# A change to a kernel

A Trainium2 kernel in raw Bass. Each change is traced through the code before it is run; then its result is given, and at the end why.

## The inputs

The reference program's inputs, by name, type and shape:

~~~text
x: float32 [4, 512, 512]
ctx_512: float32 [4, 512, 128]
mask_SxS2_bk1: bool [512, 512]
mask_BxS2_bf0: bool [4, 512]
g_xattn: float32 [1]
g_ffn: float32 [1]
L0_xattn_Wq: float32 [128, 128]
L0_xattn_bq: float32 [128]
L0_xattn_Wk: float32 [128, 128]
L0_xattn_bk: float32 [128]
L0_ffn_Wg: float32 [8, 512]
L0_ffn_W1: float32 [8, 256, 512]
L0_ffn_W2: float32 [8, 512, 256]
L0_ffn_W3: float32 [8, 256, 512]
L0_ffn_bias: float32 [8]
~~~

## The kernel

This version passes the check below. Parts that the changes do not touch are left out, as marked.

~~~python
from contextlib import ExitStack
import concourse.bass as bass
from concourse import mybir
F32 = mybir.dt.float32
F32R = mybir.dt.float32r
BF16 = mybir.dt.bfloat16
U8 = mybir.dt.uint8
ALU = mybir.AluOpType
ACT = mybir.ActivationFunctionType
AX_X = mybir.AxisListType.X
ds = bass.ds
P = 128
EPS = 1e-5
TOP_K = 2
MASKED = -1e30
LOWEST = -1e29
def flamingo_gated_block(nc, x, ctx_t, wqk_t, bqk, gains_bias, attn_mask, key_mask, wg_t, experts, out):
    B, S, D = x.shape
    E = experts.shape[0]
    KC = D // P
    NT = S // P
    PIECES = experts.shape[2]
    FC = PIECES // 3
    PARTS = 3
# ... lines 25 to 27 left out
    SCALING = float(P) ** -0.5
    assert (B, S, D, E, FC) == (4, 512, 512, 8, 2)
    with ExitStack() as ctx:
# ... lines 31 to 34 left out
        def sem(name):
            return ctx.enter_context(nc.semaphore(name))
        acc = sb("acc", [P, B * NT * D])
        xt_hi = sb("xt_hi", [P, B * GRP], F32R)
        xt_lo = sb("xt_lo", [P, B * GRP], F32R)
        w_hi = sb("w_hi", [P, 2, PIECES, D], F32R)
        w_lo = sb("w_lo", [P, 2, PIECES, D], F32R)
        w_raw = sb("w_raw", [P, PIECES, D])
        g_hi = sb("g_hi", [P, 2, FC, S], F32R)
        g_lo = sb("g_lo", [P, 2, FC, S], F32R)
        th = sb("th", [P, FC, S])
        gate = sb("gate", [P, FC, S])
        ctx_sb = sb("ctx_sb", [P, S])
        wqk_sb = sb("wqk_sb", [P, 2 * P])
        bqk_sb = sb("bqk_sb", [P, 2])
        q_sb = sb("q_sb", [P, S])
        k_sb = sb("k_sb", [P, S])
        attn_neg = sb("attn_neg", [P, NT, S], BF16)
        key_u8 = sb("key_u8", [P, B * S], U8)
        key_neg = sb("key_neg", [P, S], BF16)
        neg = sb("neg", [P, 2, S], BF16)
        prob = sb("prob", [P, 2, S])
        xn = sb("xn", [P, D])
        xt_f32 = sb("xt_f32", [P, KC, P])
        ident = sb("ident", [P, P])
        attn_u8 = gate[:, 0, :].bitcast(U8).rearrange("p (t s) -> p t s", t=NT)
        bn1 = sb("bn1", [P, NT, 6])
        mv1 = sb("mv1", [P, NT, 2])
        ve1 = sb("ve1", [P, NT])
        rstd1 = sb("rstd1", [P, NT])
        rs1 = sb("rs1", [P, NT])
        zmax = sb("zmax", [P, NT])
        nbias = sb("nbias", [P, NT])
        psum_row = sb("psum_row", [P, NT])
        rden = sb("rden", [P, NT])
        rgain = sb("rgain", [P, NT])
# ... lines 71 to 76 left out
        minus_half = sb("minus_half", [P, NT])
        gb_sb = sb("gb_sb", [P, 2 + E])
        tg = sb("tg", [P, 2])
        half_gain = sb("half_gain", [P, 1])
        wg_sb = sb("wg_sb", [P, KC, E])
        lg = sb("lg", [P, NT, E])
        lt = sb("lt", [P, NT, E])
        sig = sb("sig", [P, NT, E])
        sc = sb("sc", [P, NT, E])
        before = sb("before", [P, E, E], BF16)
        above = sb("above", [P, NT, E, E], BF16)
        ties = sb("ties", [P, NT, E, E], BF16)
        rank = sb("rank", [P, NT, E])
        picked = sb("picked", [P, NT, E])
        wsum = sb("wsum", [P, NT])
        wrec = sb("wrec", [P, NT])
        wts = sb("wts", [P, B * NT * E])
        ps_h = [[psum(f"ps_h{m}_{c}") for c in range(FC)] for m in (1, 3)]
        ps_o = [psum(f"ps_o{i}") for i in range(2)]
        ps_s = psum("ps_s")
        ps_t = psum("ps_t")
# ... lines 98 to 104 stand in the diff
        s_ctx_in = sem("s_ctx_in")
        s_x_in = sem("s_x_in")
        s_w_in = [sem(f"s_w_in{part}") for part in range(PARTS)]
        s_out = sem("s_out")
        s_zero = sem("s_zero")
        s_ident = sem("s_ident")
        s_half = sem("s_half")
        s_attn_neg = sem("s_attn_neg")
        s_neg = sem("s_neg")
        s_rstd1 = sem("s_rstd1")
# ... lines 115 to 117 left out
        s_xlo = sem("s_xlo")
        s_glo = sem("s_glo")
        s_whi = sem("s_whi")
        s_wlo = sem("s_wlo")
        s_proj = sem("s_proj")
# ... lines 123 to 128 stand in the diff
        s_tg = sem("s_tg")
        s_qk = sem("s_qk")
        s_exp = sem("s_exp")
        s_sq = sem("s_sq")
        s_xn = sem("s_xn")
        s_xt32 = sem("s_xt32")
        s_xhi = sem("s_xhi")
# ... lines 136 to 138 left out
        s_bn1 = sem("s_bn1")
        s_mv1 = sem("s_mv1")
        s_ve1 = sem("s_ve1")
        s_rs1 = sem("s_rs1")
# ... lines 143 to 145 left out
        s_rden = sem("s_rden")
        s_rgain = sem("s_rgain")
        s_x1 = sem("s_x1")
        s_nmean = sem("s_nmean")
        s_key_neg = sem("s_key_neg")
        s_lg = sem("s_lg")
# ... lines 152 to 166 stand in the diff
        def _(sp):
            def load_ctx(b):
                sp.dma_start(ctx_sb[:], ctx_t[ds(b, 1)].rearrange("a p n -> p (a n)")).then_inc(s_ctx_in, 16)
            def load_x(b):
                sp.dma_start(acc[:, ds(b * (NT * D), NT * D)].rearrange("p (t n) -> p t n", t=NT),
                             x[ds(b, 1)].rearrange("a (t p) n -> p (a t) n", p=P)).then_inc(s_x_in, 16)
            def load_w(e, part):
                a, z = 2 * part, 2 * part + 2
                sp.dma_start(w_raw[:, a:z, :], experts[ds(e, 1), :, a:z, :].rearrange("a p m n -> p (a m) n")).then_inc(
# ... lines 176 to 183 stand in the diff
                    sp.dma_start(key_u8[:], key_mask.partition_broadcast(P)).then_inc(s_masks_in, 16)
                    sp.dma_start(attn_u8, attn_mask.rearrange("(t p) n -> p t n", p=P)).then_inc(s_masks_in, 16)
            load_w(0, 0)
            load_w(0, 1)
            sp.dma_start(wg_sb[:], wg_t).then_inc(s_wg_in, 16)
            load_w(0, 2)
            load_x(1)
            sp.wait_ge(s_proj, 2)
# ... lines 192 to 209 stand in the diff
                             acc[:, ds(tile * D, D)]).then_inc(s_out, 16)
            with sp.Fori(0, B) as g:
                for t in range(NT):
                    sp.wait_ge(s_acc, (g + B * (E - 1)) * NT + t + 1)
                    store_tile(g * NT + t, t)
            sp.wait_ge(s_out, 16 * B * NT)
        @block.gpsimd
        def _(pool):
            def wait_apart(done, value):
                pool.wait_ge(done, value)
                if not isinstance(value, int):
                    pool.sem_inc(s_apart_pool, 1)
# ... lines 222 to 233 stand in the diff
                wait_apart(s_sq, tile + 1)
                pool.tensor_scalar(ve2[:, col], sqsum2[:, col], 1.0 / D, EPS, ALU.mult, ALU.add).then_inc(s_ve2, 1)
                pool.wait_ge(s_ve2, tile + 1)
                pool.tensor_tensor(rstd2[:, col], ve2[:, col], minus_half[:, col], ALU.pow).then_inc(s_rstd2, 1)
                pool.wait_ge(s_rstd2, tile + 1)
                pool.tensor_tensor(shift2[:, col], rstd2[:, col], nmean2[:, col], ALU.mult).then_inc(s_shift2, 1)
            def split_x_lo(b, t):
                tile = b * NT + t
                pool.wait_ge(s_xhi, tile + 1)
# ... lines 243 to 256 stand in the diff
                a, z = 2 * part, 2 * part + 2
                wait_apart(s_w_in[part], 16 * (e + 1))
                pool.tensor_copy(w_hi[:, slot, a:z, :], w_raw[:, a:z, :]).then_inc(s_whi, 1)
                split_w_lo(e, slot, part)
            pool.memset(ident[:], 0.0).then_inc(s_zero, 1)
            pool.memset(before[:], 1.0).then_inc(s_zero, 1)
            pool.memset(minus_half[:], -0.5).then_inc(s_half, 1)
            pool.wait_ge(s_zero, 2)
            pool.affine_select(out=ident[:], in_=ident[:], compare_op=ALU.not_equal, fill=1.0, base=0,
                               pattern=[[-1, P]], channel_multiplier=1).then_inc(s_ident, 1)
# ... lines 267 to 278 stand in the diff
            rstd_second(0, 1)
            split_x_lo(0, 0)
            rstd_second(0, 2)
# ... lines 282 to 306 stand in the diff
            def pair(b):
                masks(b + 1, 0)
                rstd_first(b + 1)
                masks(b + 1, 1)
                masks(b + 1, 2)
                rstd_second(b + 1, 0)
                split_g_lo(2 * b, 0, 0)
                masks(b + 1, 3)
                rstd_second(b + 1, 1)
                split_g_lo(2 * b, 0, 1)
                split_x_lo(b + 1, 0)
                split_x_lo(b + 1, 1)
                rstd_second(b + 1, 2)
                split_g_lo(2 * b + 1, 1, 0)
                split_x_lo(b + 1, 2)
                rstd_second(b + 1, 3)
                split_g_lo(2 * b + 1, 1, 1)
                split_x_lo(b + 1, 3)
            with pool.Fori(1, B - 1) as b:
# ... lines 326 to 329 left out
            pool.wait_ge(s_h3, FC * (n + 1))
# ... lines 331 to 335 left out
            split_w(2, 0, 2)
            def expert(e, slot, loads_next):
                for g in range(B):
                    n = B * e + g
                    if loads_next and g > 0:
                        if g == 1:
                            wait_apart(s_o, NT * B * e)
                        split_w(e + 1, 1 - slot, g - 1)
                    split_g_lo(n, g % 2, 0)
                    split_g_lo(n, g % 2, 1)
            with pool.Fori(1, E // 2 - 1) as p:
                for slot in range(2):
                    expert(2 * p + slot, slot, True)
            expert(E - 2, 0, True)
            expert(E - 1, 1, False)
        @block.scalar
        def _(act):
            def wait_apart(done, value):
                act.wait_ge(done, value)
                if not isinstance(value, int):
                    act.sem_inc(s_apart_act, 1)
            def project(b, i, bank=ps_s):
                act.wait_ge(s_proj, 2 * b + i + 1)
                act.activation((q_sb, k_sb)[i][:], bank[:], ACT.Identity,
# ... lines 360 to 371 stand in the diff
                if not (isinstance(tile, int) and tile < 1):
                    act.wait_ge(s_xpose, tile)
# ... lines 374 to 389 stand in the diff
            def hidden_tanh(n, c):
                k = n * FC + c
                act.wait_ge(s_h1, k + 1)
                if not (isinstance(k, int) and k < FC):
                    act.wait_ge(s_gate, k - FC + 1)
                act.activation(th[:, c, :], ps_h[0][c][:], ACT.Tanh, scale=0.5).then_inc(s_th, 1)
            def split_g_hi(n, par, c):
                k = n * FC + c
                act.wait_ge(s_prod, k + 1)
                if not (isinstance(n, int) and n < 2):
                    act.wait_ge(s_o, NT * (n - 1))
                act.copy(g_hi[:, par, c, :], gate[:, c, :]).then_inc(s_ghi, 1)
            def split_w_hi(slot, part):
# ... lines 403 to 449 stand in the diff
            normed(1, 2)
            exponentials(1, 3)
            split_g_hi(1, 1, 0)
            hidden_tanh(1, 1)
            squares(1, 3)
            split_g_hi(1, 1, 1)
            transposed(1, 2)
            normed(1, 3)
            transposed(1, 3)
            def pair(b):
# ... lines 460 to 462 left out
                project(b + 1, 1, ps_t)
                hidden_tanh(n, 0)
                exponentials(b + 1, 0)
                split_g_hi(n, 0, 0)
                squares(b + 1, 0)
                exponentials(b + 1, 1)
                normed(b + 1, 0)
                hidden_tanh(n, 1)
                squares(b + 1, 1)
                split_g_hi(n, 0, 1)
# ... lines 473 to 485 left out
                split_g_hi(n + 1, 1, 1)
                transposed(b + 1, 3)
            with act.Fori(1, B - 1) as b:
                pair(b)
            router_tanh(B - 1)
            def hidden(n, par):
                hidden_tanh(n, 0)
                split_g_hi(n, par, 0)
                hidden_tanh(n, 1)
                split_g_hi(n, par, 1)
            with act.Fori(B - 1, B * E // 2) as u:
                hidden(2 * u, 0)
                hidden(2 * u + 1, 1)
        @block.vector
        def _(dve):
            def wait_apart(done, value):
                dve.wait_ge(done, value)
                if not isinstance(value, int):
                    dve.sem_inc(s_apart_dve, 1)
            def key_mask_row(b):
                if isinstance(b, int) and b < 1:
                    dve.wait_ge(s_masks_in, 32)
                else:
                    dve.wait_ge(s_neg, NT * b)
# ... lines 510 to 573 stand in the diff
                    dve.wait_ge(s_lt, b)
                dve.tensor_copy(lg[:, t, :], bank[:, 0:E]).then_inc(s_lg, 1)
            def router(b):
                step = [0]
# ... lines 578 to 581 left out
                full = [P, NT, E, E]
                dve.wait_ge(s_lt, b + 1)
                done(dve.tensor_scalar(sig[:], lt[:], 0.5, 0.5, ALU.mult, ALU.add))
                gate_bias = gb_sb[:, 2:2 + E].unsqueeze(1).to_broadcast([P, NT, E])
                done(dve.tensor_tensor(sc[:], sig[:], gate_bias, ALU.add))
# ... lines 587 to 590 left out
                done(dve.tensor_tensor(ties[:], ties[:], before[:].unsqueeze(1).to_broadcast(full), ALU.mult))
                done(dve.tensor_tensor(above[:], above[:], ties[:], ALU.add))
                done(dve.tensor_reduce(rank[:], above[:], AX_X, ALU.add))
                done(dve.scalar_tensor_tensor(out=picked[:], in0=rank[:], scalar=float(TOP_K), in1=sig[:],
                                              op0=ALU.is_lt, op1=ALU.mult))
                done(dve.tensor_reduce(wsum[:], picked[:], AX_X, ALU.add))
                done(dve.reciprocal(wrec[:], wsum[:]))
                dve.scalar_tensor_tensor(out=wts[:, ds(b * (NT * E), NT * E)].rearrange("p (t e) -> p t e", t=NT),
                                         in0=picked[:], scalar=half_gain[:],
                                         in1=wrec[:].unsqueeze(2).to_broadcast([P, NT, E]),
                                         op0=ALU.mult, op1=ALU.mult).then_inc(s_wts, 1)
            def gated(n, c):
                k = n * FC + c
                dve.wait_ge(s_th, k + 1)
                if not (isinstance(k, int) and k < FC):
                    dve.wait_ge(s_glo, k - FC + 1)
                dve.scalar_tensor_tensor(out=gate[:, c, :], in0=th[:, c, :], scalar=1.0, in1=ps_h[0][c][:],
                                         op0=ALU.add, op1=ALU.mult).then_inc(s_gate, 1)
            def times_h3(n, c):
                k = n * FC + c
                dve.wait_ge(s_h3, k + 1)
                dve.wait_ge(s_gate, k + 1)
                dve.tensor_tensor(gate[:, c, :], gate[:, c, :], ps_h[1][c][:], ALU.mult).then_inc(s_prod, 1)
            def add_output(n, e, g, t):
                dve.wait_ge(s_o, n * NT + t + 1)
                row = acc[:, ds((g * NT + t) * D, D)]
# ... lines 617 to 647 stand in the diff
            residual(1, 1)
            times_h3(0, 0)
            gated(0, 1)
            scores(1, 2)
            times_h3(0, 1)
            residual(1, 2)
            logits(1, 0)
            gated(1, 0)
            scores(1, 3)
            times_h3(1, 0)
            residual(1, 3)
# ... lines 659 to 669 left out
            def pair(b):
                n = 2 * b
                key_mask_row(b + 1)
                first_stats(b + 1)
                gated(n, 0)
                masked_scores(b + 1, 0)
                first_scale(b + 1)
                bias(b + 1, 0)
# ... lines 678 to 723 left out
            for t in range(NT):
                add_output(LAST, E - 1, B - 1, t)
        @block.tensor
        def _(pe):
            def project(b, i, bank=ps_s):
                pe.wait_ge(s_ctx_in, 16 * (b + 1))
                if i == 0 and not (isinstance(b, int) and b == 0):
                    pe.wait_ge(s_z, NT * b)
                pe.matmul(bank[:], wqk_sb[:, i * P:(i + 1) * P], ctx_sb[:], start=True,
                          stop=True).then_inc(s_proj, 1)
            def scores(b, t, bank=ps_s, skipped=0):
                pe.wait_ge(s_qk, 2 * b + 2)
                if t > 0 and bank is ps_s and not (isinstance(b, int) and b == 0):
                    pe.wait_ge(s_z, b * NT + t - skipped)
                pe.matmul(bank[:], q_sb[:, t * P:(t + 1) * P], k_sb[:], start=True,
                          stop=True).then_inc(s_scores, 1)
            def transpose(b, t, bank=ps_t):
                tile = b * NT + t
                pe.wait_ge(s_xn, tile + 1)
                if not (isinstance(b, int) and b == 0):
                    pe.wait_ge(s_lg, tile)
                for k in range(KC):
                    mm = pe.transpose(bank[:, k * P:(k + 1) * P], xn[:, k * P:(k + 1) * P], ident[:])
                mm.then_inc(s_xpose, 1)
            def logits(b, t, bank=ps_t):
# ... lines 749 to 755 stand in the diff
                kk = n * FC + c
                if not (isinstance(n, int) and n == 0):
                    pe.wait_ge((s_gate, s_prod)[m], kk - FC + 1)
                a, size = (0, S) if half is None else (half * (S // 2), S // 2)
                bank = ps_h[m][c][:, a:a + size]
                for k in range(KC):
                    w = slice(k * P, (k + 1) * P)
                    hi = w_hi[:, slot, 2 * c + m, w]
                    lo = w_lo[:, slot, 2 * c + m, w]
                    x_hi = xt_hi[:, ds(g * GRP + (k * S + a), size)]
                    x_lo = xt_lo[:, ds(g * GRP + (k * S + a), size)]
# ... lines 767 to 774 stand in the diff
                    pe.wait_ge(s_glo, FC * (n + 1))
                if not (isinstance(n, int) and n == 0 and t < 2):
                    pe.wait_ge(s_acc, n * NT + t - 1)
                bank = ps_o[t % 2]
                tok = slice(t * P, (t + 1) * P)
                for c in range(FC):
                    pe.matmul(bank[:], g_hi[:, par, c, tok], w_hi[:, slot, 2 * FC + c, :],
                              start=(c == 0), stop=False)
                    pe.matmul(bank[:], g_hi[:, par, c, tok], w_lo[:, slot, 2 * FC + c, :],
                              start=False, stop=False)
# ... lines 785 to 792 stand in the diff
            scores(0, 1, first_s[1])
# ... lines 794 to 839 stand in the diff
            logits(1, 2)
            output(0, 0, 0, 2)
# ... lines 842 to 848 stand in the diff
                pe.wait_ge(s_xlo, NT * (b + 1))
                project(b + 1, 0)
                pe.wait_ge(s_lg, NT * (b + 1))
                project(b + 1, 1, ps_t)
                hidden(n, 0, b, 0, 0)
                scores(b + 1, 0)
                hidden(n, 0, b, 0, 1)
                scores(b + 1, 1)
                hidden(n, 0, b, 1, 0)
                hidden(n, 0, b, 1, 1)
# ... lines 859 to 861 left out
                scores(b + 1, 2)
# ... lines 863 to 867 left out
                hidden(n + 1, 1, b, 0, 0)
                scores(b + 1, 3)
                hidden(n + 1, 1, b, 0, 1)
                transpose(b + 1, 2)
                hidden(n + 1, 1, b, 1, 0)
                logits(b + 1, 2)
                hidden(n + 1, 1, b, 1, 1)
# ... lines 875 to 880 left out
            with pe.Fori(1, B - 1) as b:
                pair(b)
            pe.wait_ge(s_xhi, NT * B)
            pe.wait_ge(s_xlo, NT * B)
            def unit(n, slot, g, prev_n, prev_par, prev_slot):
                for c in range(FC):
                    hidden(n, slot, g, c, 0)
                    hidden(n, slot, g, c, 1)
                for t in range(NT):
                    output(prev_n, prev_par, prev_slot, t)
            unit(2 * B - 2, 0, B - 1, 2 * B - 3, 1, 1)
            unit(2 * B - 1, 1, B - 1, 2 * B - 2, 0, 0)
# ... lines 893 to 901 stand in the diff
            for t in range(NT):
                output(LAST, 1, 1, t)
def kernel(x, ctx_512, mask_SxS2_bk1, mask_BxS2_bf0, g_xattn, g_ffn, L0_xattn_Wq, L0_xattn_bq, L0_xattn_Wk,
# ... lines 905 to 909 left out
    B, S, D = x.shape
    E, F, _ = L0_ffn_W1.shape
    fc, kc = F // P, D // P
    def hidden_layout(w):
        w = np.asarray(w).reshape(E, fc, P, kc, P).transpose(0, 4, 1, 3, 2)
        return w.reshape(E, P, fc, 1, D)
    w13 = np.concatenate([hidden_layout(L0_ffn_W1), hidden_layout(L0_ffn_W3)], axis=3).reshape(E, P, 2 * fc, D)
    w2 = np.asarray(L0_ffn_W2).reshape(E, D, fc, P).transpose(0, 3, 2, 1)
    arrays = {
# ... lines 919 to 921 left out
        "bqk": np.stack([np.asarray(L0_xattn_bq), np.asarray(L0_xattn_bk)], axis=1),
        "gains_bias": np.concatenate([np.asarray(g_xattn), np.asarray(g_ffn), np.asarray(L0_ffn_bias)]),
# ... lines 924 to 936 left out
~~~

## The check

Each version is built for the chip and then run in the instruction-level simulator with its race detector on. The run must end, and the outputs must be finite and agree with the reference within bounds. A version can fail by a data race, a semaphore race, a deadlock, NaN or inf, wrong values, a read of memory that it has not written, or a refusal by the build. The simulator fills memory that was never written with NaN and refuses most reads of bytes that still belong to an earlier tile.

## Change 1, to the kernel above

~~~diff
--- before.py
+++ after.py
@@ -98,7 +98,8 @@
         first_s = [ps_o[1], ps_s, ps_o[0], ps_o[1]]
         first_t = [ps_t, ps_s, ps_o[0], ps_o[1]]
         s_wqk_in = sem("s_wqk_in")
-        s_const = sem("s_const")
+        s_bqk_in = sem("s_bqk_in")
+        s_gains_in = sem("s_gains_in")
         s_wg_in = sem("s_wg_in")
         s_x0_in = [sem(f"s_x0_in{t}") for t in range(NT)]
         s_masks_in = sem("s_masks_in")
@@ -123,6 +124,7 @@
         s_scores = sem("s_scores")
         s_xpose = sem("s_xpose")
         s_logits = sem("s_logits")
+        s_first = sem("s_first")
         s_h1 = sem("s_h1")
         s_h3 = sem("s_h3")
         s_o = sem("s_o")
@@ -152,15 +154,29 @@
         s_rt = sem("s_rt")
         s_wts = sem("s_wts")
         s_hg = sem("s_hg")
-        s_wlo0 = sem("s_wlo0")
+        s_whi01 = sem("s_whi01")
+        s_wlo01 = sem("s_wlo01")
         s_gate = sem("s_gate")
         s_prod = sem("s_prod")
         s_acc = sem("s_acc")
         s_apart_dve = sem("s_apart_dve")
         s_apart_pool = sem("s_apart_pool")
         s_apart_act = sem("s_apart_act")
-        def wlo_count(e, part):
-            return 3 * e + (part - 1)
+        def split_count(e, part):
+            if isinstance(e, int) and e < 2:
+                return e + 1
+            return PARTS * (e - 1) + part
+        def scale_count(b, t):
+            return 1 if isinstance(b, int) and b == 0 and t == 0 else b + 2
+        def row_buffer(b, t):
+            if isinstance(b, int) and b == 0 and t >= 2:
+                return th[:, t - 2, :]
+            return prob[:, t % 2, :]
+        def transposed_f32(b, t):
+            if isinstance(b, int) and b == 0 and t < 2:
+                return gate[:, t, :].rearrange("p (k s) -> p k s", k=KC)
+            return xt_f32[:]
+        WARM = (5, 12)
         RT = 10
         block = ctx.enter_context(nc.Block())
         @block.sync
@@ -176,8 +192,8 @@
                     s_w_in[part], 16)
             sp.dma_start(wqk_sb[:], wqk_t).then_inc(s_wqk_in, 16)
             load_ctx(0)
-            sp.dma_start(bqk_sb[:], bqk).then_inc(s_const, 16)
-            sp.dma_start(gb_sb[:], gains_bias.partition_broadcast(P)).then_inc(s_const, 16)
+            sp.dma_start(bqk_sb[:], bqk).then_inc(s_bqk_in, 16)
+            sp.dma_start(gb_sb[:], gains_bias.partition_broadcast(P)).then_inc(s_gains_in, 16)
             for t in range(NT):
                 sp.dma_start(acc[:, t * D:(t + 1) * D], x[0, t * P:(t + 1) * P, :]).then_inc(s_x0_in[t], 16)
                 if t == 0:
@@ -192,18 +208,25 @@
             load_ctx(1)
             for part in range(PARTS):
                 if part < 2:
-                    sp.wait_ge(s_wlo0, part + 1)
+                    sp.wait_ge(s_wlo01, part + 1)
+                    sp.wait_ge(s_first, part + 1)
                 else:
-                    sp.wait_ge(s_wlo, wlo_count(0, part))
+                    sp.wait_ge(s_wlo, split_count(0, part))
                 load_w(1, part)
             with sp.Fori(2, B) as b:
                 sp.wait_ge(s_x_in, 16 * b - 16)
                 load_x(b)
                 sp.wait_ge(s_proj, 2 * b)
                 load_ctx(b)
-            with sp.Fori(2, E) as e:
+            for part in range(PARTS):
+                if part < 2:
+                    sp.wait_ge(s_wlo01, 2 + part + 1)
+                else:
+                    sp.wait_ge(s_wlo, split_count(1, part))
+                load_w(2, part)
+            with sp.Fori(3, E) as e:
                 for part in range(PARTS):
-                    sp.wait_ge(s_wlo, wlo_count(e - 1, part))
+                    sp.wait_ge(s_wlo, split_count(e - 1, part))
                     load_w(e, part)
             def store_tile(tile, t):
                 sp.dma_start(out[ds(tile, 1)].rearrange("a p n -> p (a n)"),
@@ -222,12 +245,14 @@
             def masks(b, t):
                 tile = b * NT + t
                 pool.wait_ge(s_key_neg, b + 1)
+                if isinstance(b, int) and b == 0:
+                    pool.wait_ge(s_attn_neg, t + 1)
                 if not (isinstance(tile, int) and tile < 2):
                     pool.wait_ge(s_zmax, tile - 1)
                 pool.tensor_tensor(neg[:, t % 2, :], attn_neg[:, t, :], key_neg[:], ALU.add).then_inc(s_neg, 1)
-            def rstd_first(b):
-                pool.wait_ge(s_ve1, b + 1)
-                pool.tensor_tensor(rstd1[:], ve1[:], minus_half[:], ALU.pow).then_inc(s_rstd1, 1)
+            def rstd_first(b, a=0, z=NT):
+                pool.wait_ge(s_ve1, scale_count(b, z - 1))
+                pool.tensor_tensor(rstd1[:, a:z], ve1[:, a:z], minus_half[:, a:z], ALU.pow).then_inc(s_rstd1, 1)
             def rstd_second(b, t):
                 tile = b * NT + t
                 col = slice(t, t + 1)
@@ -243,14 +268,14 @@
                 cols = (slice(None), slice(None), slice(t * P, (t + 1) * P))
                 hi = xt_hi[:, ds(b * GRP, GRP)].rearrange("p (k s) -> p k s", k=KC)[cols]
                 lo = xt_lo[:, ds(b * GRP, GRP)].rearrange("p (k s) -> p k s", k=KC)[cols]
-                pool.tensor_tensor(lo, xt_f32[:], hi.bitcast(F32), ALU.subtract).then_inc(s_xlo, 1)
+                pool.tensor_tensor(lo, transposed_f32(b, t), hi.bitcast(F32), ALU.subtract).then_inc(s_xlo, 1)
             def split_g_lo(n, par, c):
                 pool.wait_ge(s_ghi, n * FC + c + 1)
                 pool.tensor_tensor(g_lo[:, par, c, :], gate[:, c, :], g_hi[:, par, c, :].bitcast(F32),
                                    ALU.subtract).then_inc(s_glo, 1)
             def split_w_lo(e, slot, part):
                 a, z = 2 * part, 2 * part + 2
-                pool.wait_ge(s_whi, PARTS * e + part + 1)
+                pool.wait_ge(s_whi, split_count(e, part))
                 pool.tensor_tensor(w_lo[:, slot, a:z, :], w_raw[:, a:z, :], w_hi[:, slot, a:z, :].bitcast(F32),
                                    ALU.subtract).then_inc(s_wlo, 1)
             def split_w(e, slot, part):
@@ -267,12 +292,10 @@
             pool.affine_select(out=before[:], in_=before[:], compare_op=ALU.is_gt, fill=0.0, base=0,
                                pattern=[[1, E], [-1, E]], channel_multiplier=0).then_inc(s_ident, 1)
             pool.wait_ge(s_half, 1)
-            pool.wait_ge(s_masks_in, 32)
-            pool.tensor_scalar(attn_neg[:], attn_u8, MASKED, 1.0, ALU.mult, ALU.mult).then_inc(s_attn_neg, 1)
-            pool.wait_ge(s_attn_neg, 1)
+            rstd_first(0, 0, 1)
             masks(0, 0)
-            rstd_first(0)
             masks(0, 1)
+            rstd_first(0, 1, NT)
             masks(0, 2)
             rstd_second(0, 0)
             masks(0, 3)
@@ -282,25 +305,23 @@
             split_x_lo(0, 1)
             rstd_second(0, 3)
             split_x_lo(0, 2)
+            rstd_first(1)
+            masks(1, 0)
             split_x_lo(0, 3)
-            masks(1, 0)
-            rstd_first(1)
             masks(1, 1)
-            split_w_lo(0, 0, 2)
             masks(1, 2)
             rstd_second(1, 0)
-            split_w_lo(1, 1, 0)
+            split_w_lo(0, 0, 2)
             rstd_second(1, 1)
-            split_w_lo(1, 1, 1)
             split_g_lo(0, 0, 0)
             masks(1, 3)
             split_g_lo(0, 0, 1)
+            split_x_lo(1, 0)
             rstd_second(1, 2)
-            split_x_lo(1, 0)
+            split_x_lo(1, 1)
             split_w_lo(1, 1, 2)
-            split_x_lo(1, 1)
+            rstd_second(1, 3)
             split_g_lo(1, 1, 0)
-            rstd_second(1, 3)
             split_g_lo(1, 1, 1)
             split_x_lo(1, 2)
             split_x_lo(1, 3)
@@ -360,12 +381,12 @@
                                bias=bqk_sb[:, i:i + 1]).then_inc(s_qk, 1)
             def exponentials(b, t):
                 act.wait_ge(s_nb, b * NT + t + 1)
-                act.activation(prob[:, t % 2, :], prob[:, t % 2, :], ACT.Exp, bias=nbias[:, t:t + 1],
+                act.activation(row_buffer(b, t), row_buffer(b, t), ACT.Exp, bias=nbias[:, t:t + 1],
                                scale=rs1[:, t:t + 1], accum_out=psum_row[:, t:t + 1]).then_inc(s_exp, 1)
             def squares(b, t):
                 tile = b * NT + t
                 wait_apart(s_nmean, tile + 1)
-                act.activation(prob[:, t % 2, :], acc[:, ds(tile * D, D)], ACT.Square,
+                act.activation(row_buffer(b, t), acc[:, ds(tile * D, D)], ACT.Square,
                                bias=nmean2[:, t:t + 1], accum_out=sqsum2[:, t:t + 1]).then_inc(s_sq, 1)
             def normed(b, t):
                 tile = b * NT + t
@@ -374,16 +395,23 @@
                 wait_apart(s_shift2, tile + 1)
                 act.activation(xn[:], acc[:, ds(tile * D, D)], ACT.Identity, bias=shift2[:, t:t + 1],
                                scale=rstd2[:, t:t + 1]).then_inc(s_xn, 1)
-            def transposed(b, t, bank=ps_t):
+            def transposed_whole(b, t, bank=ps_t):
                 tile = b * NT + t
                 act.wait_ge(s_xpose, tile + 1)
-                if not (isinstance(tile, int) and tile < 1):
+                if not (isinstance(tile, int) and tile < 3):
                     act.wait_ge(s_logits, tile)
                     act.wait_ge(s_xlo, tile)
-                src = bank[:].rearrange("p (k s) -> p k s", k=KC)
-                act.copy(xt_f32[:], src).then_inc(s_xt32, 1)
+                act.copy(transposed_f32(b, t), bank[:].rearrange("p (k s) -> p k s", k=KC)).then_inc(s_xt32, 1)
+            def transposed_hi(b, t, bank=ps_t):
                 act.copy(xt_hi[:, ds(b * GRP, GRP)].rearrange("p (k s) -> p k s", k=KC)[:, :, t * P:(t + 1) * P],
-                         src).then_inc(s_xhi, 1)
+                         bank[:].rearrange("p (k s) -> p k s", k=KC)).then_inc(s_xhi, 1)
+            def transposed(b, t, bank=ps_t):
+                transposed_whole(b, t, bank)
+                transposed_hi(b, t, bank)
+            def attention_mask(t):
+                if t == 0:
+                    act.wait_ge(s_masks_in, 32)
+                act.activation(attn_neg[:, t, :], attn_u8[:, t, :], ACT.Copy, scale=MASKED).then_inc(s_attn_neg, 1)
             def router_tanh(b):
                 act.wait_ge(s_lg, NT * (b + 1))
                 act.activation(lt[:], lg[:], ACT.Tanh, scale=0.5).then_inc(s_lt, 1)
@@ -403,47 +431,48 @@
                 a, z = 2 * part, 2 * part + 2
                 act.wait_ge(s_w_in[part], 16 * (slot + 1))
                 act.copy(w_hi[:, slot, a:z, :], w_raw[:, a:z, :]).then_inc(s_whi, 1)
-            act.wait_ge(s_const, 32)
+            act.wait_ge(s_gains_in, 16)
             act.activation(tg[:], gb_sb[:, 0:2], ACT.Tanh).then_inc(s_tg, 1)
+            act.wait_ge(s_bqk_in, 16)
             project(0, 0)
             project(0, 1, ps_o[0])
+            for t in range(NT):
+                attention_mask(t)
             exponentials(0, 0)
-            split_w_hi(0, 0)
             exponentials(0, 1)
             squares(0, 0)
-            split_w_hi(0, 1)
-            normed(0, 0)
             exponentials(0, 2)
             squares(0, 1)
-            transposed(0, 0)
+            normed(0, 0)
+            exponentials(0, 3)
+            transposed_whole(0, 0)
             normed(0, 1)
-            exponentials(0, 3)
             squares(0, 2)
-            transposed(0, 1, first_t[1])
+            transposed_hi(0, 0)
+            transposed_whole(0, 1, first_t[1])
             normed(0, 2)
+            squares(0, 3)
+            transposed_hi(0, 1, first_t[1])
+            transposed(0, 2, first_t[2])
+            normed(0, 3)
+            transposed(0, 3, first_t[3])
             project(1, 0)
             project(1, 1, ps_t)
-            squares(0, 3)
-            transposed(0, 2, first_t[2])
-            normed(0, 3)
-            split_w_hi(0, 2)
-            transposed(0, 3, first_t[3])
             exponentials(1, 0)
-            split_w_hi(1, 0)
             exponentials(1, 1)
             squares(1, 0)
-            split_w_hi(1, 1)
+            split_w_hi(0, 2)
+            hidden_tanh(0, 0)
+            squares(1, 1)
             normed(1, 0)
             router_tanh(0)
-            hidden_tanh(0, 0)
-            squares(1, 1)
+            exponentials(1, 2)
+            split_g_hi(0, 0, 0)
             hidden_tanh(0, 1)
-            split_g_hi(0, 0, 0)
-            exponentials(1, 2)
-            split_g_hi(0, 0, 1)
             transposed(1, 0)
             normed(1, 1)
             squares(1, 2)
+            split_g_hi(0, 0, 1)
             hidden_tanh(1, 0)
             split_w_hi(1, 2)
             transposed(1, 1)
@@ -510,64 +539,77 @@
                 dve.tensor_scalar(key_neg[:], key_u8[:, ds(b * S, S)], MASKED, None,
                                   ALU.mult).then_inc(s_key_neg, 1)
             def first_stats(b):
-                if isinstance(b, int) and b == 0:
-                    for t in range(NT):
-                        dve.wait_ge(s_x0_in[t], 16)
-                        dve.bn_stats(bn1[:, t, :], acc[:, t * D:(t + 1) * D]).then_inc(s_bn1, 1)
-                        if t == 1:
-                            key_mask_row(0)
-                else:
-                    wait_apart(s_x_in, 16 * b)
-                    for t in range(NT):
-                        dve.bn_stats(bn1[:, t, :], acc[:, ds((b * NT + t) * D, D)]).then_inc(s_bn1, 1)
+                wait_apart(s_x_in, 16 * b)
                 for t in range(NT):
+                    dve.bn_stats(bn1[:, t, :], acc[:, ds((b * NT + t) * D, D)]).then_inc(s_bn1, 1)
+                first_variance(b)
+            def first_variance(b, a=0, z=NT):
+                for t in range(a, z):
                     wait_apart(s_bn1, b * NT + t + 1)
                     dve.bn_aggr(mv1[:, t, :], bn1[:, t, :]).then_inc(s_mv1, 1)
-                dve.wait_ge(s_mv1, NT * (b + 1))
-                dve.tensor_scalar(ve1[:], mv1[:, :, 1], EPS, None, ALU.add).then_inc(s_ve1, 1)
-            def first_scale(b):
-                dve.wait_ge(s_rstd1, b + 1)
-                dve.tensor_scalar(rs1[:], rstd1[:], SCALING, None, ALU.mult).then_inc(s_rs1, 1)
-            def masked_scores(b, t, bank=ps_s):
+                dve.wait_ge(s_mv1, NT * b + z)
+                dve.tensor_scalar(ve1[:, a:z], mv1[:, a:z, 1], EPS, None, ALU.add).then_inc(s_ve1, 1)
+            def batch0_stats(t):
+                dve.wait_ge(s_x0_in[t], 16)
+                dve.bn_stats(bn1[:, t, :], acc[:, t * D:(t + 1) * D]).then_inc(s_bn1, 1)
+            def first_scale(b, a=0, z=NT):
+                dve.wait_ge(s_rstd1, scale_count(b, z - 1))
+                dve.tensor_scalar(rs1[:, a:z], rstd1[:, a:z], SCALING, None, ALU.mult).then_inc(s_rs1, 1)
+            def weighted_scores(b, t, bank=ps_s):
                 tile = b * NT + t
                 dve.wait_ge(s_scores, tile + 1)
-                if not (isinstance(tile, int) and tile < 2):
+                if not (isinstance(b, int) and b == 0):
                     dve.wait_ge(s_sq, tile - 1)
-                dve.scalar_tensor_tensor(out=prob[:, t % 2, :], in0=acc[:, ds(tile * D, D)],
+                dve.scalar_tensor_tensor(out=row_buffer(b, t), in0=acc[:, ds(tile * D, D)],
                                          scalar=mv1[:, t, 0:1], in1=bank[:], op0=ALU.subtract,
                                          op1=ALU.mult).then_inc(s_z, 1)
+            def row_maximum(b, t):
+                tile = b * NT + t
                 dve.wait_ge(s_z, tile + 1)
                 wait_apart(s_neg, tile + 1)
-                dve.tensor_tensor_reduce(prob[:, t % 2, :], prob[:, t % 2, :], neg[:, t % 2, :], 1.0, LOWEST,
+                dve.tensor_tensor_reduce(row_buffer(b, t), row_buffer(b, t), neg[:, t % 2, :], 1.0, LOWEST,
                                          ALU.add, ALU.max, zmax[:, t:t + 1]).then_inc(s_zmax, 1)
+            def masked_scores(b, t, bank=ps_s):
+                weighted_scores(b, t, bank)
+                row_maximum(b, t)
             def bias(b, t):
                 dve.wait_ge(s_zmax, b * NT + t + 1)
-                dve.wait_ge(s_rs1, b + 1)
+                dve.wait_ge(s_rs1, scale_count(b, t))
                 dve.scalar_tensor_tensor(out=nbias[:, t:t + 1], in0=zmax[:, t:t + 1], scalar=-1.0,
                                          in1=rs1[:, t:t + 1], op0=ALU.mult, op1=ALU.mult).then_inc(s_nb, 1)
             def scores(b, t, bank=ps_s):
                 masked_scores(b, t, bank)
                 bias(b, t)
-            def split_first_w_lo(part):
+            def split_w(e, part):
                 a, z = 2 * part, 2 * part + 2
-                dve.wait_ge(s_whi, part + 1)
-                dve.tensor_tensor(w_lo[:, 0, a:z, :], w_raw[:, a:z, :], w_hi[:, 0, a:z, :].bitcast(F32),
-                                  ALU.subtract).then_inc(s_wlo0, 1)
-            def residual(b, t):
+                dve.wait_ge(s_w_in[part], 16 * (e + 1))
+                dve.tensor_copy(w_hi[:, e, a:z, :], w_raw[:, a:z, :]).then_inc(s_whi01, 1)
+                dve.wait_ge(s_whi01, 2 * e + part + 1)
+                dve.tensor_tensor(w_lo[:, e, a:z, :], w_raw[:, a:z, :], w_hi[:, e, a:z, :].bitcast(F32),
+                                  ALU.subtract).then_inc(s_wlo01, 1)
+            def inverse_sum(b, t):
+                dve.wait_ge(s_exp, b * NT + t + 1)
+                dve.reciprocal(rden[:, t:t + 1], psum_row[:, t:t + 1]).then_inc(s_rden, 1)
+            def row_gain(b, t):
+                dve.wait_ge(s_rden, b * NT + t + 1)
+                dve.tensor_scalar(rgain[:, t:t + 1], rden[:, t:t + 1], tg[:, 0:1], None,
+                                  ALU.mult).then_inc(s_rgain, 1)
+            def add_attention(b, t):
                 tile = b * NT + t
                 row = acc[:, ds(tile * D, D)]
-                dve.wait_ge(s_exp, tile + 1)
-                dve.reciprocal(rden[:, t:t + 1], psum_row[:, t:t + 1]).then_inc(s_rden, 1)
-                dve.wait_ge(s_rden, tile + 1)
-                dve.tensor_scalar(rgain[:, t:t + 1], rden[:, t:t + 1], tg[:, 0:1], None,
-                                  ALU.mult).then_inc(s_rgain, 1)
                 dve.wait_ge(s_rgain, tile + 1)
-                dve.scalar_tensor_tensor(out=row, in0=prob[:, t % 2, :], scalar=rgain[:, t:t + 1], in1=row,
+                dve.scalar_tensor_tensor(out=row, in0=row_buffer(b, t), scalar=rgain[:, t:t + 1], in1=row,
                                          op0=ALU.mult, op1=ALU.add,
                                          accum_out=sum2[:, t:t + 1]).then_inc(s_x1, 1)
-                dve.wait_ge(s_x1, tile + 1)
+            def minus_mean(b, t):
+                dve.wait_ge(s_x1, b * NT + t + 1)
                 dve.tensor_scalar(nmean2[:, t:t + 1], sum2[:, t:t + 1], -1.0 / D, None,
                                   ALU.mult).then_inc(s_nmean, 1)
+            def residual(b, t):
+                inverse_sum(b, t)
+                row_gain(b, t)
+                add_attention(b, t)
+                minus_mean(b, t)
             def logits(b, t, bank=ps_t):
                 dve.wait_ge(s_logits, b * NT + t + 1)
                 if t == 0 and not (isinstance(b, int) and b < 1):
@@ -617,31 +659,56 @@
                 dve.scalar_tensor_tensor(out=row, in0=ps_o[t % 2][:],
                                          scalar=wts[:, ds((g * NT + t) * E + e, 1)], in1=row,
                                          op0=ALU.mult, op1=ALU.add).then_inc(s_acc, 1)
+            batch0_stats(0)
+            first_variance(0, 0, 1)
+            key_mask_row(0)
+            batch0_stats(1)
+            batch0_stats(2)
+            weighted_scores(0, 0, first_s[0])
+            batch0_stats(3)
+            row_maximum(0, 0)
+            first_scale(0, 0, 1)
+            bias(0, 0)
+            first_variance(0, 1, NT)
+            weighted_scores(0, 1, first_s[1])
             dve.wait_ge(s_tg, 1)
             dve.tensor_scalar(half_gain[:], tg[:, 1:2], 0.5, None, ALU.mult).then_inc(s_hg, 1)
-            first_stats(0)
-            masked_scores(0, 0, first_s[0])
-            first_scale(0)
-            bias(0, 0)
-            scores(0, 1, first_s[1])
-            residual(0, 0)
-            split_first_w_lo(0)
-            scores(0, 2, first_s[2])
-            residual(0, 1)
-            split_first_w_lo(1)
-            scores(0, 3, first_s[3])
-            residual(0, 2)
+            inverse_sum(0, 0)
+            row_gain(0, 0)
+            first_scale(0, 1, NT)
+            row_maximum(0, 1)
+            bias(0, 1)
+            add_attention(0, 0)
+            minus_mean(0, 0)
+            weighted_scores(0, 2, first_s[2])
+            inverse_sum(0, 1)
+            row_gain(0, 1)
+            row_maximum(0, 2)
+            bias(0, 2)
+            add_attention(0, 1)
+            minus_mean(0, 1)
+            weighted_scores(0, 3, first_s[3])
+            inverse_sum(0, 2)
+            row_gain(0, 2)
+            row_maximum(0, 3)
+            bias(0, 3)
+            add_attention(0, 2)
+            minus_mean(0, 2)
+            split_w(0, 0)
+            residual(0, 3)
+            split_w(0, 1)
+            key_mask_row(1)
+            first_stats(1)
             logits(0, 0)
-            key_mask_row(1)
-            residual(0, 3)
             logits(0, 1, first_t[1])
-            first_stats(1)
             first_scale(1)
+            split_w(1, 0)
             logits(0, 2, first_t[2])
             dve.wait_ge(s_hg, 1)
             dve.wait_ge(s_ident, 2)
             scores(1, 0)
             logits(0, 3, first_t[3])
+            split_w(1, 1)
             scores(1, 1, ps_t)
             residual(1, 0)
             gated(0, 0)
@@ -749,7 +816,7 @@
                 pe.wait_ge(s_xt32, b * NT + t + 1)
                 pe.wait_ge(s_xhi, b * NT + t + 1)
                 for k in range(KC):
-                    mm = pe.matmul(bank[:, 0:E], xt_f32[:, k, :], wg_sb[:, k, :], start=(k == 0),
+                    mm = pe.matmul(bank[:, 0:E], transposed_f32(b, t)[:, k, :], wg_sb[:, k, :], start=(k == 0),
                                    stop=(k == KC - 1))
                 mm.then_inc(s_logits, 1)
             def hidden(n, slot, g, c, m, half=None):
@@ -767,8 +834,21 @@
                     pe.matmul(bank, hi, x_hi, start=(k == 0), stop=False)
                     pe.matmul(bank, hi, x_lo, start=False, stop=False)
                     mm = pe.matmul(bank, lo, x_hi, start=False, stop=(k == KC - 1))
-                if half != 0:
-                    mm.then_inc((s_h1, s_h3)[m], 1)
+                mm.then_inc((s_h1, s_h3)[m], 1)
+            def first_hidden(t, c):
+                if t == 0:
+                    pe.wait_ge(s_w_in[c], 16)
+                if c == 0:
+                    pe.wait_ge(s_xt32, t + 1)
+                for m in range(2):
+                    for k in range(KC):
+                        mm = pe.matmul(ps_h[m][c][:, t * P:(t + 1) * P], w_raw[:, 2 * c + m, k * P:(k + 1) * P],
+                                       transposed_f32(0, t)[:, k, :], start=(k == 0), stop=(k == KC - 1))
+                if t == 1:
+                    mm.then_inc(s_first, 1)
+            def keep_clock(count):
+                for i in range(count):
+                    pe.matmul(ps_h[1][1][:, 0:P], ident[:], ident[:], start=True, stop=True)
             def output(n, par, slot, t):
                 if t == 0:
                     pe.wait_ge(s_ghi, FC * (n + 1))
@@ -785,8 +865,9 @@
                     mm = pe.matmul(bank[:], g_lo[:, par, c, tok], w_hi[:, slot, 2 * FC + c, :],
                                    start=False, stop=(c == FC - 1))
                 mm.then_inc(s_o, 1)
+            pe.wait_ge(s_ident, 2)
+            keep_clock(WARM[0])
             pe.wait_ge(s_wqk_in, 16)
-            pe.wait_ge(s_ident, 2)
             project(0, 0)
             project(0, 1, ps_o[0])
             scores(0, 0, first_s[0])
@@ -794,46 +875,46 @@
             scores(0, 2, first_s[2])
             pe.wait_ge(s_z, 1)
             scores(0, 3, first_s[3])
+            keep_clock(WARM[1])
             pe.wait_ge(s_wg_in, 16)
             transpose(0, 0)
+            first_hidden(0, 0)
+            transpose(0, 1, first_t[1])
+            first_hidden(0, 1)
             logits(0, 0)
-            transpose(0, 1, first_t[1])
+            first_hidden(1, 0)
+            transpose(0, 2, first_t[2])
+            first_hidden(1, 1)
             logits(0, 1, first_t[1])
+            transpose(0, 3, first_t[3])
             pe.wait_ge(s_lg, 2)
             project(1, 0)
-            pe.wait_ge(s_xlo, 2)
-            pe.wait_ge(s_wlo0, 1)
-            hidden(0, 0, 0, 0, 0, half=0)
             project(1, 1, ps_t)
-            transpose(0, 2, first_t[2])
-            hidden(0, 0, 0, 0, 1, half=0)
             logits(0, 2, first_t[2])
-            pe.wait_ge(s_wlo0, 2)
-            hidden(0, 0, 0, 1, 0, half=0)
-            transpose(0, 3, first_t[3])
             scores(1, 0)
-            hidden(0, 0, 0, 1, 1, half=0)
+            scores(1, 1, ps_t)
             logits(0, 3, first_t[3])
-            scores(1, 1, ps_t)
+            pe.wait_ge(s_wlo01, 2)
             pe.wait_ge(s_xlo, 4)
             hidden(0, 0, 0, 0, 0, half=1)
             hidden(0, 0, 0, 0, 1, half=1)
             scores(1, 2, skipped=1)
             hidden(0, 0, 0, 1, 0, half=1)
             hidden(0, 0, 0, 1, 1, half=1)
-            pe.wait_ge(s_wlo, wlo_count(1, 0))
+            pe.wait_ge(s_wlo01, 3)
             hidden(1, 1, 0, 0, 0)
             pe.wait_ge(s_z, NT + 2)
             transpose(1, 0)
             hidden(1, 1, 0, 0, 1)
             logits(1, 0)
             scores(1, 3)
-            pe.wait_ge(s_wlo, wlo_count(1, 1))
+            pe.wait_ge(s_wlo01, 4)
             hidden(1, 1, 0, 1, 0)
             transpose(1, 1)
             hidden(1, 1, 0, 1, 1)
             logits(1, 1)
             pe.wait_ge(s_lg, 4)
+            pe.wait_ge(s_wlo, split_count(0, 2))
             output(0, 0, 0, 0)
             transpose(1, 2)
             output(0, 0, 0, 1)
@@ -842,7 +923,7 @@
             transpose(1, 3)
             output(0, 0, 0, 3)
             logits(1, 3)
-            pe.wait_ge(s_wlo, wlo_count(1, 2))
+            pe.wait_ge(s_wlo, split_count(1, 2))
             def pair(b):
                 n = 2 * b
                 pe.wait_ge(s_xhi, NT * (b + 1))
@@ -893,9 +974,9 @@
             with pe.Fori(1, E // 2) as p:
                 for slot in range(2):
                     n = p * (2 * B) + slot * B
-                    pe.wait_ge(s_wlo, wlo_count(p * 2 + slot, 1))
+                    pe.wait_ge(s_wlo, split_count(p * 2 + slot, 1))
                     unit(n, slot, 0, n - 1, 1, 1 - slot)
-                    pe.wait_ge(s_wlo, wlo_count(p * 2 + slot, 2))
+                    pe.wait_ge(s_wlo, split_count(p * 2 + slot, 2))
                     unit(n + 1, slot, 1, n, 0, slot)
                     unit(n + 2, slot, 2, n + 1, 1, slot)
                     unit(n + 3, slot, 3, n + 2, 0, slot)
~~~

### Trace

1. Hunks, in order.
- Semaphores: `s_const` becomes `s_bqk_in` and `s_gains_in`; `s_first`, `s_whi01`, `s_wlo01` are added.
- Helpers: `split_count`, `scale_count`, `row_buffer` (batch 0 rows 2, 3 in `th`), `transposed_f32` (batch 0 tiles 0, 1 in `gate`).
- SP: weight loads wait on the new counts; expert 2 leaves the loop.
- Pool: mask scaling goes to ACT; `rstd_first` is split by columns; prologue reordered.
- ACT: `transposed` is split in two, `attention_mask` is new; prologue reordered.
- DVE: statistics, scores and residual are cut into pieces, `split_w` added; prologue reordered.
- PE: `first_hidden`, `keep_clock`; prologue reordered; final waits use `split_count`.

2. Weight counts. DVE calls `split_w` as (0,0), (0,1), (1,0), (1,1), so `s_wlo01` reaches 1 to 4 and the wait `s_whi01 >= 2 * e + part + 1` asks 1 to 4. `s_wlo` receives part 2 of expert 0 (1) and of expert 1 (2), as `split_count` returns e + 1. Expert 2 asks 3, 4, 5; expert 3 starts at 6; expert 7 ends at 3*6+2 = 20. In SP's loop, e = 3 part 0 waits for `split_count(2, 0)` = 3, the split that frees that piece. The counts agree.

3. Does load_w(1, 0) overwrite `w_raw` while PE reads it? `first_hidden(t, c)` reads rows 2c and 2c+1, which is part c. Its `s_first` increment comes at t == 1, after both m, and SP waits for `s_first >= part + 1` as well as `s_wlo01`. PE matmuls complete in program order, as the Trainium skill's TensorE page states, so the last increment covers the earlier reads. Closed.

4. Does `first_hidden` lose partial sums? Each group of four k runs to its end before the next group starts in that bank. A later start clears bits over the bank but leaves data, per the Trainium skill's PSUM page; columns 0:256 stay while `half=1` writes 256:512. `keep_clock` touches ps_h[1][1] only before these. `s_h1` and `s_h3` still rise once per c. Closed.

5. Buffers borrowed. `attn_u8` lies in gate[:,0,:]; all four `attention_mask` calls precede `transposed_whole(0, 0)` on ACT, and between them ACT's exponentials(0, 3) waits for `s_nb` 4, which follows `s_neg` 4 and so `s_attn_neg` 4. `gated(0, 0)` overwrites gate only after `s_th >= 1`, which follows `s_h1 >= 1` from PE after `s_xlo >= 4` and after both `first_hidden` and logits(0, 0). th[:,0,:] is last written by squares(0, 2); Pool's rstd_second(0, 2) waits for its `s_sq` 3 before giving `s_shift2` 3, which ACT's normed(0, 2) waits for before hidden_tanh(0, 0). xt_f32 is first written by tile 2; tile 3 waits for `s_logits >= 3` and `s_xlo >= 3`. All closed.

6. Scale counts. `s_ve1`, `s_rstd1` and `s_rs1` each get 1 (column 0), 2 (columns 1:4), 3 (batch 1), 4 (batch 2), 5 (batch 3). `scale_count` gives 1, 2, 3, 4, 5. Closed.

7. Batch 0 progress. Pool rstd_first(0, 0, 1) needs `s_ve1` 1, given before DVE needs `neg`. exponentials(0, 2) needs `s_nb` 3, whose bias(0, 2) needs `s_exp` 2 and `s_neg` 3, both available. squares(0, 2) needs `s_nmean` 3, reached after bias(0, 3). transposed(0, 3) needs `s_logits` 3; PE reaches logits(0, 2) after `s_lg >= 2`, and DVE's logits(0, 1) needs only first_stats(1) and earlier work. This part advances.

8. Batch 1 progress on ACT. The new order is: exponentials(1, 0), exponentials(1, 1), squares(1, 0), split_w_hi(0, 2), hidden_tanh(0, 0), squares(1, 1), normed(1, 0), router_tanh(0), exponentials(1, 2), split_g_hi(0, 0, 0), hidden_tanh(0, 1). Through router_tanh(0), every need is met: `s_nmean` 6 comes from residual(1, 1), after gated(0, 0), which needs `s_th` 1 from hidden_tanh(0, 0); `s_shift2` 5 comes from rstd_second(1, 0).

9. What does exponentials(1, 2) need? `act.wait_ge(s_nb, b * NT + t + 1)` asks 7. Only `bias` increments `s_nb`. Batch 0 gives 4, scores(1, 0) and scores(1, 1) give 6, and the seventh is in scores(1, 2).

10. Where is scores(1, 2) on DVE? After the hunk ending at gated(0, 0), the untouched lines follow without a gap: `residual(1, 1)`, `times_h3(0, 0)`, `gated(0, 1)`, `scores(1, 2)`. gated(0, 1) has k = 0*2+1 = 1 and executes `dve.wait_ge(s_th, k + 1)`, asking 2.

11. Can `s_th` reach 2 beforehand? Only `hidden_tanh` increments it. hidden_tanh(0, 0) gives 1; the second is hidden_tanh(0, 1), two calls after exponentials(1, 2) on ACT. In the removed order, hidden_tanh(0, 1) came before exponentials(1, 2), which let gated(0, 1) pass. No other call to either function stands between.

12. Could another engine break the ring? ACT stops at `s_nb >= 7` with the value 6; DVE stops at `s_th >= 2` with the value 1. PE, Pool and SP never increment either semaphore. PE may finish hidden(0, 0, 0, 1, 0, half=1) and raise `s_h1` to 2, yet the tanh that would use it sits behind ACT's stopped wait. The ring has two edges and depends on no timing.

13. Remaining places, briefly. Bank reuse: project(1, 0) on ps_s follows `s_lg >= 2` and `s_z >= 4`; scores(1, 1) on ps_t follows `s_qk >= 4`; output(0, 0, 0, 0) follows `s_lg >= 4`. Nothing there fails sooner. The ACT mask operation reads u8 and writes bf16 in SBUF; no printed line refuses it.

14. Weighing: the only fault found is the cycle between exponentials(1, 2) on ACT and gated(0, 1) on DVE, certain on every schedule and met in the straight-line prologue before any loop of those engines. The borrowed buffers and the weight counts close. The forecast is a deadlock with both engines waiting for ever.

Verdict before the run: it deadlocks (chance of passing: 3 in 100).

### Result

The version deadlocked.

~~~text
DeadlockException: Deadlock detected!
simulate(): machine quiescent with 11 timeline(s) still parked — deadlock:
  Core 0: ACT waits for DVE, DVE waits for ACT.
  The program has branches, so an instruction said to be still to come may never run.
  Core 0: ACT is stuck at I-782 (Activation, kernel.py:384): s_nb (Sem152) is 6 and must be >= 7. DVE I-1268 (TensorScalarPtr, kernel.py:578) would add 1, but comes 7 instructions after I-1259, where DVE is stuck; 5 more instructions would add to it.
  Core 0: DVE is stuck at I-1259 (TensorScalarPtr, kernel.py:649): s_th (Sem144) is 1 and must be >= 2. ACT I-786 (Activation, kernel.py:423) would add 1, but comes 2 instructions after I-782, where ACT is stuck; 10 more instructions would add to it.
  Core 0: PL is stuck at I-310 (TensorTensor, kernel.py:274): s_ghi (Sem145) is 0 and must be >= 1. ACT I-784 (TensorCopy, kernel.py:429) would add 1, but comes 1 instruction after I-782, where ACT is stuck; 11 more instructions would add to it.
  Core 0: SP is stuck at I-3747 (FusedRegOps
~~~

## Trying a fix

Steps 9 to 12 found this ring. The message matches: ACT, in `exponentials(1, 2)`, has `s_nb` 6 of 7; DVE, in `gated(0, 1)`, has `s_th` 1 of 2. Pool's `s_ghi` 0 of 1 follows from ACT's stop; SP's line is cut. `hidden_tanh(0, 1)` must again precede the exponentials.

~~~diff
--- before.py
+++ after.py
@@ -467,7 +467,7 @@
             normed(1, 0)
             router_tanh(0)
+            hidden_tanh(0, 1)
             exponentials(1, 2)
             split_g_hi(0, 0, 0)
-            hidden_tanh(0, 1)
             transposed(1, 0)
             normed(1, 1)
~~~

`hidden_tanh(0, 1)` needs only `s_h1` 2. PE reaches it with `s_wlo01` 2, `s_xlo` 4 and `s_z` 5, none of which needs the seventh `s_nb`. DVE then passes `gated(0, 1)` into `scores(1, 2)`. No count changes, and `th[:, 1, :]` was released by `squares(0, 3)`. The later printed prologue orders also advance; the main risk is a hidden race in the borrowed buffers or left-out DVE lines. Chance of passing: 85 in 100.

The patched version passed the check.

The run confirms that moving `hidden_tanh(0, 1)` forward cures the ring and that no fault stood behind it in the simulator; the patched version was not run on a chip. It gives up the place of `exponentials(1, 2)` ahead of that tanh. The cause says the tanh "must again precede the exponentials"; the code shows a second place, DVE's order of `gated(0, 1)` and `scores(1, 2)`.

## Why change 1 failed

The rule comes from the code and the message: a wait must not stand ahead, on its own queue, of work that its increment depends on. DVE's order of `gated(0, 1)` before `scores(1, 2)` also stands in the passing kernel; there ACT's `hidden_tanh(0, 1)` preceded `exponentials(1, 2)`, so nothing closed the ring. The Trainium skill's PSUM page calls the ScalarE and VectorE queues strict FIFO, so a chip would hang too (not run).

The trace in hindsight. The forecast of a deadlock was right, and steps 9 to 12 decided it. One detail is false. Step 7 says that DVE's `logits(0, 1)` "needs only first_stats(1) and earlier work"; the code also has `dve.wait_ge(s_logits, b * NT + t + 1)`, which asks 2 and is met by PE's `logits(0, 1)`, so nothing changes. The deciding DVE calls are printed without a gap. The failing run shows that batch 0 advances this far; the loops of ACT, DVE, Pool and PE and the weight counts from expert 2 on were first exercised by the patched version, which passed.

To carry over. When calls are reordered on one engine of hand-synchronised code, list the moved calls' waits and check, for each, that the engine supplying the increment does not first wait, directly or through another engine, for something the move has put later; here ACT's new order had to be matched against DVE's order of `gated(0, 1)` and `scores(1, 2)`.
